# A change to a kernel

A Trainium2 kernel in raw Bass. Each change is traced through the code before it is run; then its result is given, and at the end why.

## The inputs

From the reference program:

~~~python
kernel_name = 'mk_flamingo_gated_d2_seqx_r4_17af46'
~~~

The reference program's inputs, by name, type and shape:

~~~text
x: float32 [8, 256, 512]
ctx_2048: float32 [8, 256, 512]
fside_S2_0: float32 [256]
mask_Bx1x2048_fk1: float32 [8, 1, 512]
g_xattn: float32 [2]
g_ffn: float32 [2]
L0_xattn_Wq: float32 [256, 256]
L0_xattn_bq: float32 [256]
L0_xattn_Wk: float32 [256, 256]
L0_xattn_bk: float32 [256]
L0_xattn_Wv: float32 [256, 256]
L0_xattn_bv: float32 [256]
L0_ffn_w_gate: float32 [2048, 512]
L0_ffn_w_up: float32 [2048, 512]
L0_ffn_w_down: float32 [512, 2048]
L1_xattn_k: float32 [32, 512]
L1_ffn_w_fc: float32 [2048, 512]
L1_ffn_w_proj: float32 [512, 2048]
~~~

## The kernel

This version passes the check below. Parts that the changes do not touch are left out, as marked.

~~~python
from contextlib import ExitStack
import concourse.bass as bass
from concourse import mybir
F32 = mybir.dt.float32
BF16 = mybir.dt.bfloat16
ALU = mybir.AluOpType
# ... lines 7 to 13 stand in the diff
CT = C // P
LT = L // P
ROWT = B * CT
HEADS, HD = 16, 16
UH = 8
NEG = 1.0e6
FF = 2048
# ... lines 21 to 35 left out
def ln_stats(core, r):
    LN_STEPS = ROWT + 7
    nc, X, mean, rstd = core.nc, core.X, core.mean, core.rstd
    with ExitStack() as free:
# ... lines 40 to 42 left out
        with nc.Block() as block:
            @block.vector
            def _(dve):
                if r == 0:
                    dve.wait_ge(core.x_loaded, 16)
                with dve.Fori(0, ROWT) as t:
                    nc.vector.bn_stats(st[:, bass.ds(t, 1), :], X[:, bass.ds(t, 1), :]).then_inc(stats_step, 1)
# ... lines 50 to 61 left out
                nc.vector.tensor_tensor(tmp[:, 3, :], tmp[:, 1, :], tmp[:, 2, :], ALU.add).then_inc(var_ready, 1)
                dve.wait_ge(std_ready, r + 1)
                nc.vector.reciprocal(rstd[:], tmp[:, 0, :]).then_inc(stats_step, 1)
                dve.wait_ge(stats_step, n[0] + 1)
            @block.scalar
            def _(act):
                act.wait_ge(var_ready, r + 1)
                nc.scalar.activation(tmp[:, 0, :], tmp[:, 3, :], ACT.Sqrt).then_inc(std_ready, 1)
def phase_setup(core, ctx, A):
    nc = core.nc
    with ExitStack() as free:
        def sb(name, shape, dt):
            return free.enter_context(nc.sbuf_tensor(name, shape, dt))
        def sem(name):
            return ctx.enter_context(nc.semaphore(name))
# ... lines 77 to 80 left out
        core.x_loaded = sem("x_loaded")
# ... lines 82 to 84 left out
        with nc.Block() as block:
            @block.sync
            def _(sp):
                sp.dma_start(m8[:, 0, :], A["mask"].rearrange("b a l -> (b a) l")).then_inc(m_loaded, 16)
                sp.dma_start(core.gates[:, 0:2], A["g_xattn"].unsqueeze(0).to_broadcast([P, 2])).then_inc(g_loaded, 16)
                sp.dma_start(core.gates[:, 2:4], A["g_ffn"].unsqueeze(0).to_broadcast([P, 2])).then_inc(g_loaded, 16)
                sp.dma_start(core.X[:], A["x"].rearrange("b (ct p) l -> p (b ct) l", p=P)).then_inc(core.x_loaded, 16)
                sp.dma_start(core.ident[:], A["ident"]).then_inc(c_loaded, 16)
                sp.wait_ge(rows_ready, 1)
                sp.dma_start(core.mask_q, rows8[:, 0]).then_inc(rows_stored, 16)
                sp.dma_start(core.mask_k, rows8[:, 1]).then_inc(rows_stored, 16)
                sp.wait_ge(rows_stored, 32)
                sp.wait_ge(c_loaded, 16)
                sp.wait_ge(core.x_loaded, 16)
            @block.scalar
            def _(act):
                act.wait_ge(g_loaded, 32)
                nc.scalar.activation(core.tanh_g[:], core.gates[:], ACT.Tanh).then_inc(tanh_done, 1)
                act.wait_ge(tanh_done, 1)
            @block.vector
            def _(dve):
# ... lines 106 to 114 left out
                for side in range(2):
                    src = m8[:, side, :]
# ... lines 117 to 126 left out
def phase_project(core, ctx, A):
    nc, X = core.nc, core.X
    with ExitStack() as free:
        def sb(name, shape, dt):
            return free.enter_context(nc.sbuf_tensor(name, shape, dt))
        def sem(name):
            return ctx.enter_context(nc.semaphore(name))
# ... lines 134 to 147 left out
        wsum = sb("w_sums_b", [P, 2, 3], F32)
# ... lines 149 to 155 left out
        w_loaded, s_loaded = sem("wqkv_loaded"), sem("small_loaded")
# ... lines 157 to 170 left out
        with nc.Block() as block:
            @block.sync
            def _(sp):
                for i, n in enumerate(("wqT", "wkT", "wvT")):
                    sp.dma_start(w[:, i], A[n].rearrange("(k p) o -> p k o", p=P)).then_inc(w_loaded, 16)
                sp.dma_start(bias[:, 0, :], A["bq"]).then_inc(s_loaded, 16)
                sp.dma_start(bias[:, 1, :], A["bk"]).then_inc(s_loaded, 16)
                sp.dma_start(bv[:], A["bv"].unsqueeze(0).to_broadcast([P, C])).then_inc(s_loaded, 16)
                sp.dma_start(ms[:], A["mask_cols"]).then_inc(s_loaded, 16)
# ... lines 180 to 212 left out
            def _(act):
                def pair(i, first):
                    for p in range(2):
# ... lines 216 to 234 left out
                        for s in range(2):
                            act.wait_ge(p3_ready, 4 * i + 2 * p + s + 1)
                            for j in range(3):
                                dst = (core.q_parts, core.k_parts)[s]
# ... lines 239 to 248 left out
            def _(pe):
                pe.wait_ge(w_loaded, 48)
# ... lines 251 to 276 left out
                pe.wait_ge(wrun_ready, B + 1)
                nc.tensor.matmul(ps[:, 0, 0:3], ones[:], wrun[:], start=True, stop=True).then_inc(wtot_ready, 1)
            @block.vector
            def _(dve):
# ... lines 281 to 284 left out
                def normalise(b, i, p, early):
                    for ct in range(CT):
                        if not early:
                            dve.wait_ge(q_done, 2 * i + p - 1)
                        nc.vector.tensor_scalar(xn[:, p, ct:ct + 1, :], X[:, bass.ds(CT * b + ct, 1), :],
                                                core.mean[:, bass.ds(CT * b + ct, 1)],
                                                core.rstd[:, bass.ds(CT * b + ct, 1)],
                                                ALU.subtract, ALU.mult).then_inc(xn_ready, 1)
                def add_sums(i, p, earliest):
# ... lines 294 to 296 left out
                    nc.vector.tensor_tensor(wrun[:], wrun[:], wsum[:, p, :], ALU.add).then_inc(wrun_ready, 1)
                def pair(i, first, last):
                    for p in range(2):
# ... lines 300 to 324 left out
                        for lt in range(LT):
                            dve.wait_ge(vt_ready, 8 * i + 4 * p + lt + 1)
# ... lines 327 to 345 left out
def phase_attention(core, ctx, A):
    nc, X = core.nc, core.X
    DW = UH * L // P
    with ExitStack() as free:
        def sb(name, shape, dt):
            return free.enter_context(nc.sbuf_tensor(name, shape, dt))
        def sem(name):
            return ctx.enter_context(nc.semaphore(name))
# ... lines 354 to 366 left out
        S = free.enter_context(nc.psum_tensor("ps_s", [P, 4, L], F32))
        M = free.enter_context(nc.psum_tensor("ps_m", [P, 2, L], F32))
        O = free.enter_context(nc.psum_tensor("ps_o", [P, L], F32))
        R = free.enter_context(nc.psum_tensor("ps_r", [P, L], F32))
# ... lines 371 to 383 left out
        inv_ready, w_ready, att_ready, x_updated = (sem(n) for n in ("inv_ready", "w_ready", "att_ready", "x_updated"))
# ... lines 385 to 400 left out
        with nc.Block() as block:
            @block.sync
            def _(sp):
                def load_unit(b, slot, h):
# ... lines 405 to 409 left out
                    for dst, src in ((Q, core.mask_q), (K, core.mask_k)):
                        s = src[bass.ds(b, 1)].rearrange("a r l -> r a l").to_broadcast([EXTRA, UH, L])
                        sp.dma_start(dst[MASK_ROW:MASK_ROW + EXTRA, slot], s).then_inc(qk_loaded[slot], 16)
                def load_batch(b, par):
                    sp.dma_start(V[:, par].rearrange("p a h d -> p (a h d)"),
                                 core.v_rows[bass.ds(b, 1)].rearrange("a p n -> p (a n)")).then_inc(v_loaded[par], 16)
# ... lines 416 to 450 left out
                def batch(b, par, first, last):
                    for h in range(2):
                        u = 2 * b + h
                        if not last:
# ... lines 455 to 457 left out
                            if h == 0 and not first:
                                sp.wait_ge(pv_step, 2 * STEPS * b)
                                sp.wait_ge(w_ready, 2 * b - 1)
                        if not (first and h == 0):
                            normalise(u - 1, 1 - h, b + h - 1)
                        if h == 0 and not last:
                            if not first:
                                sp.wait_ge(w_ready, 2 * b)
# ... lines 466 to 477 left out
            def _(pool):
# ... lines 479 to 481 left out
                def batch(b, par, first, last):
                    for h in range(2):
# ... lines 484 to 486 left out
                        nc.gpsimd.tensor_tensor(inv_all[:, h, :], inv_all[:, h, :], mb[:, par, :], ALU.mult)\
                            .then_inc(w_ready, 1)
                        pool.wait_ge(w_ready, 2 * b + h + 1)
# ... lines 490 to 609 left out
            def _(dve):
                def reduce_tile(v, h, tile):
                    dve.wait_ge(max_mm, TILES * v + tile + 1)
                    nc.vector.tensor_reduce(mneg[:, h, tile % LT, tile // LT:tile // LT + 1], M[:, tile % 2, :],
                                            AX.X, ALU.max, negate=True).then_inc(max_red, 1)
# ... lines 615 to 622 left out
                def invert(u, h, b):
                    dve.wait_ge(den_placed[h], 16 * (b + 1))
                    nc.vector.reciprocal(inv[:, h, :], den[:, h, :]).then_inc(inv_ready, 1)
# ... lines 626 to 667 left out
FP8_MAX = 448.0
GROUP = 8
NGRP = C // GROUP
def same(t, n):
    return isinstance(t, int) and t == n
def early(t):
    return isinstance(t, int) and t < 2
def over_tiles(eng, n, tile):
    tile(0, 0, True, False)
    tile(1, 1, False, False)
    with eng.Fori(1, n // 2 - 1) as i:
        tile(2 * i, 0, False, False)
        tile(2 * i + 1, 1, False, False)
    tile(n - 2, 0, False, False)
    tile(n - 1, 1, False, True)
def phase_bitlinear(core, ctx, A):
    nc, X = core.nc, core.X
    with ExitStack() as free:
        def sb(name, shape, dt):
            return free.enter_context(nc.sbuf_tensor(name, shape, dt))
        def sem(name):
            return ctx.enter_context(nc.semaphore(name))
# ... lines 690 to 693 left out
        h = sb("h_f", [P, 2, FF], F32)
        hq = sb("hq_f", [P, 2, FF], BF16)
# ... lines 696 to 698 left out
        G = free.enter_context(nc.psum_tensor("ps_g", [P, 2, 2, L], F32))
        XTP = free.enter_context(nc.psum_tensor("ps_xt", [P, 2 * L], BF16))
        HTP = free.enter_context(nc.psum_tensor("ps_ht", [P, 2, 2 * L], BF16))
        D = free.enter_context(nc.psum_tensor("ps_d", [P, L], F32))
        x_step, xq_ready, xt_done, xT_ready = sem("xf_step"), sem("xq_ready"), sem("xt_done"), sem("xT_ready")
        gu_done, sig_ready, h_ready, h_step, ha_ready, hq_ready = (sem(n) for n in (
            "gu_done", "sig_ready", "h_ready", "h_step", "ha_ready", "hq_ready"))
# ... lines 706 to 715 stand in the diff
                    pe.wait_ge(xq_ready, t + 1)
                    for lt in range(LT):
                        mm = nc.tensor.transpose(XTP[:, lt * P:(lt + 1) * P], xq[:, par, lt * P:(lt + 1) * P],
                                                 core.ident16[:])
                    mm.then_inc(xt_done, 1)
                def turn_h(t, par, first):
# ... lines 722 to 799 left out
            def _(dve):
                def col(par, c):
                    return sc[:, par, c:c + 1]
                def prepare(t, par, n):
# ... lines 804 to 811 left out
                    step(nc.vector.tensor_reduce(col(par, AMAX), xn[:, par, :], AX.X, ALU.max,
                                                 apply_absolute_value=True))
# ... lines 814 to 835 left out
                def chunk_max(t, par, c):
                    dve.wait_ge(h_ready, NCH * t + c + 1)
                    nc.vector.tensor_reduce(col(par, H0 + c), h[:, par, c * L:(c + 1) * L], AX.X, ALU.max,
                                            apply_absolute_value=True).then_inc(hmax_ready, 1)
# ... lines 840 to 848 left out
                def tile(t, par, first, last):
# ... lines 850 to 854 left out
                    for c in range(NCH):
                        dve.wait_ge(sig_ready, NCH * t + c + 1)
                        if c == 0 and not early(t):
# ... lines 858 to 860 left out
                        if c:
                            chunk_max(t, par, c - 1)
                        if c == 1 and not last:
                            if not first:
                                dve.wait_ge(xt_done, t)
                            prepare(t + 1, 1 - par, t + 1)
# ... lines 867 to 872 stand in the diff
                        update(t, par)
                over_tiles(dve, ROWT, tile)
def phase_longconv(core, ctx, A):
    nc, X = core.nc, core.X
    with ExitStack() as free:
        def sb(name, shape, dt):
            return free.enter_context(nc.sbuf_tensor(name, shape, dt))
        def sem(name):
# ... lines 881 to 909 stand in the diff
                    pe.wait_ge(xl_ready, t + 1)
                    if not early(t):
                        pe.wait_ge(vT_ready, t - 1)
                    for lt in range(LT):
                        mm = nc.tensor.transpose(Y[:, par, 0, lt * P:(lt + 1) * P], xn[:, par, lt * P:(lt + 1) * P],
                                                 core.ident[:])
                    mm.then_inc(vt_turned, 1)
                over_tiles(pe, ROWT, tile)
            @block.vector
            def _(dve):
                def tile(t, par, first, last):
                    if not early(t):
                        dve.wait_ge(vt_turned, t - 1)
                    nc.vector.tensor_scalar(xn[:, par:par + 1, :], X[:, bass.ds(t, 1), :],
                                            core.mean[:, bass.ds(t, 1)], core.rstd[:, bass.ds(t, 1)],
                                            ALU.subtract, ALU.mult).then_inc(xl_ready, 1)
                    if not first:
                        copy(t - 1, 1 - par)
                    if last:
                        copy(t, par)
                def copy(t, par):
                    dve.wait_ge(vt_turned, t + 1)
                    dst = vT[:].rearrange("p l b (ct c) -> p l (b ct) c", ct=CT)[:, :, bass.ds(t, 1), :]
# ... lines 933 to 958 stand in the diff
                def tile(g, par, first, last):
                    if not early(g):
# ... lines 961 to 986 stand in the diff
                                                  kv[:, par, m, :], start=(m == 0), stop=(m == lt))
                    mm.then_inc(y_done, 1)
                over_tiles(pe, NGRP, tile)
            @block.vector
# ... lines 991 to 1014 stand in the diff
            def _(pe):
# ... lines 1016 to 1022 stand in the diff
                                                 core.ident[:])
                    mm.then_inc(o_turned, 1)
                over_tiles(pe, ROWT, tile)
            @block.gpsimd
            def _(pool):
                def tile(t, par, first, last):
# ... lines 1029 to 1035 stand in the diff
            @block.vector
            def _(dve):
                nc.vector.memset(core.warm[:], 0.0).then_inc(start3, 1)
                def tile(t, par, first, last):
                    dve.wait_ge(o_turned, t + 1)
                    xt = X[:, bass.ds(t, 1), :]
                    nc.vector.scalar_tensor_tensor(xt, Y[:, par, 0:1, :], core.tanh_g[:, 1:2], xt, ALU.mult, ALU.add)\
                        .then_inc(xl_updated, 1)
                over_tiles(dve, ROWT, tile)
TWO20 = 2.0 ** 20
# ... lines 1046 to 1116 stand in the diff
    with ExitStack() as free:
        def sb(name, shape, dt):
            return free.enter_context(nc.sbuf_tensor(name, shape, dt))
        def sem(name):
            return ctx.enter_context(nc.semaphore(name))
        x8T = sb("x8T", [P, LT, ROWT * P], BF16)
        s = sb("s8", [P, 16], F32)
        MX, MA, SX, RX, RX20, C1, ZM, ZA, Z1, HM, HS, RH, RH20, CO = range(14)
        def col(c):
            return s[:, c:c + 1]
        abs_ready = sem("x8_abs")
        s_step, mx_ready, all_ready = sem("s8_step"), sem("x8_mx"), sem("x8_all")
        xn_ready, anchored, shifted, x8_ready, x8_turned, x8T_ready = (sem(n) for n in (
            "xn8_ready", "x8_anchored", "x8_shifted", "x8_ready", "x8_turned", "x8T_ready"))
        with ExitStack() as early_bufs:
            xn = early_bufs.enter_context(nc.sbuf_tensor("xn8", [P, ROWT, L], F32))
            anchor = early_bufs.enter_context(nc.sbuf_tensor("x8_anchor", [P, ROWT, L], F32))
# ... lines 1134 to 1136 left out
            with nc.Block() as block:
                @block.scalar
                def _(act):
                    act.wait_ge(xn_ready, ROWT)
                    for q in range(4):
                        nc.scalar.activation(anchor[:, 4 * q:4 * q + 4, :], xn[:, 4 * q:4 * q + 4, :], ACT.Abs)\
                            .then_inc(abs_ready, 1)
                @block.gpsimd
                def _(pool):
                    pool.wait_ge(mx_ready, 1)
                    nc.gpsimd.partition_all_reduce(col(MA), col(MX), P, bass.bass_isa.ReduceOp.max)\
                        .then_inc(all_ready, 1)
                @block.tensor
                def _(pe):
                    def tile(t, par, first, last):
                        pe.wait_ge(x8_ready, t + 1)
                        if not early(t):
                            pe.wait_ge(x8T_ready, t - 1)
                        for lt in range(LT):
                            mm = nc.tensor.transpose(TP[:, par, lt * P:(lt + 1) * P], x8[:, par, lt * P:(lt + 1) * P],
                                                     core.ident16[:])
                        mm.then_inc(x8_turned, 1)
                    over_tiles(pe, ROWT, tile)
                @block.vector
                def _(dve):
                    with dve.Fori(0, ROWT) as t:
                        nc.vector.tensor_scalar(xn[:, bass.ds(t, 1), :], X[:, bass.ds(t, 1), :],
                                                core.mean[:, bass.ds(t, 1)], core.rstd[:, bass.ds(t, 1)],
                                                ALU.subtract, ALU.mult).then_inc(xn_ready, 1)
                    dve.wait_ge(xn_ready, ROWT)
                    nc.vector.tensor_reduce(col(MX), xn[:], AX.XY, ALU.max, apply_absolute_value=True)\
                        .then_inc(mx_ready, 1)
                    dve.wait_ge(all_ready, 1)
# ... lines 1170 to 1178 left out
                    dve.wait_ge(abs_ready, 4)
                    def tile(t, par, first, last):
                        an = anchor[:, bass.ds(t, 1), :]
                        nc.vector.tensor_scalar(an, an, col(RX20), FLOOR8, ALU.mult, ALU.max).then_inc(anchored, 1)
                        if not first:
                            copy(t - 1, 1 - par)
                        dve.wait_ge(anchored, t + 1)
                        nc.vector.scalar_tensor_tensor(sh[:, par:par + 1, :], xn[:, bass.ds(t, 1), :], col(RX),
                                                       an, ALU.mult, ALU.add).then_inc(shifted, 1)
                        dve.wait_ge(shifted, t + 1)
# ... lines 1189 to 1192 left out
                    def copy(t, par):
                        dve.wait_ge(x8_turned, t + 1)
                        dst = x8T[:].rearrange("p l (t r) -> p l t r", r=P)[:, :, bass.ds(t, 1), :]
# ... lines 1196 to 1198 left out
                    dve.wait_ge(x8T_ready, ROWT)
# ... lines 1200 to 1215 left out
        with nc.Block() as block:
            @block.gpsimd
            def _(pool):
                pool.wait_ge(zm_ready, 1)
                nc.gpsimd.partition_all_reduce(col(ZA), col(ZM), P, bass.bass_isa.ReduceOp.max).then_inc(z_all, 1)
            @block.tensor
            def _(pe):
                def chunk(rc, first):
                    for ot in range(KT):
                        if not (first and ot < RING):
                            pe.wait_ge(z_reduced, KT * rc + ot - RING + 1)
                        hidden(rc, ot).then_inc(z_done, 1)
                over_chunks(pe, chunk)
            @block.vector
            def _(dve):
# ... lines 1231 to 1242 left out
                nc.vector.tensor_reduce(col(ZM), mx[:, 1, :], AX.X, ALU.max).then_inc(zm_ready, 1)
# ... lines 1244 to 1258 left out
        anchor = sb("y_anchor", [P, RING, L], F32)
# ... lines 1260 to 1265 left out
        with nc.Block() as block:
# ... lines 1267 to 1290 left out
            def _(act):
                def chunk(rc, first):
                    for ot in range(KT):
                        n = KT * rc + ot
                        act.wait_ge(f_done, n + 1)
                        nc.scalar.activation(rl[:, ot % RING, :], F[:, ot % RING, :], ACT.Relu, scale=col(C1))\
                            .then_inc(relu_done, 1)
                        act.wait_ge(relu_done, n + 1)
                        if not (first and ot < RING):
                            act.wait_ge(y_shifted, n - RING + 1)
                        nc.scalar.activation(y[:, ot % RING, :], rl[:, ot % RING, :], ACT.Square).then_inc(y_ready, 1)
                over_chunks(act, chunk)
            @block.vector
            def _(dve):
# ... lines 1305 to 1310 left out
                def chunk(rc, first):
                    for ot in range(KT):
# ... lines 1313 to 1320 left out
                        nc.vector.scalar_tensor_tensor(sh[:, q, :], y[:, q, :], col(RH), anchor[:, q, :], ALU.mult,
                                                       ALU.add).then_inc(y_shifted, 1)
# ... lines 1323 to 1327 left out
            def _(pool):
                def chunk(rc, first):
                    for ot in range(KT):
                        n = KT * rc + ot
                        q = ot % RING
                        pool.wait_ge(y_shifted, n + 1)
                        if not (first and ot < RING):
                            pool.wait_ge(h8_used, n - RING + 1)
                        nc.gpsimd.tensor_tensor(h8[:, q, :], sh[:, q, :], anchor[:, q, :], ALU.subtract)\
                            .then_inc(h8_ready, 1)
                over_chunks(pool, chunk)
            @block.sync
            def _(sp):
                def chunk(rc, first):
                    sp.wait_ge(x_final, 4 * rc + 4)
                    sp.dma_start(out[bass.ds(2 * rc, 2)].rearrange("b (ct p) l -> p (b ct) l", p=P),
                                 X[:, bass.ds(4 * rc, 4), :]).then_inc(out_stored, 16)
                over_chunks(sp, chunk)
                sp.wait_ge(out_stored, 16 * NRC)
def build(nc, A, out):
    core = Core()
    core.nc = nc
    core.q_parts = nc.dram_tensor("q_parts", (B, 3, C, L), BF16, kind="Internal").ap()
    core.k_parts = nc.dram_tensor("k_parts", (B, 3, C, L), BF16, kind="Internal").ap()
    core.v_rows = nc.dram_tensor("v_rows", (B, P, LT * HEADS * 32), F32, kind="Internal").ap()
    core.den_rows = nc.dram_tensor("den_rows", (2, UH, L), F32, kind="Internal").ap()
    core.inv_rows = nc.dram_tensor("inv_rows", (2, UH, L), F32, kind="Internal").ap()
    core.mask_q = nc.dram_tensor("mask_q", (B, EXTRA, L), BF16, kind="Internal").ap()
    core.mask_k = nc.dram_tensor("mask_k", (B, EXTRA, L), BF16, kind="Internal").ap()
    with ExitStack() as ctx:
        def sb(name, shape, dt):
            return ctx.enter_context(nc.sbuf_tensor(name, shape, dt))
        core.X = sb("X", [P, ROWT, L], F32)
        core.mean = sb("mean", [P, ROWT], F32)
        core.rstd = sb("rstd", [P, ROWT], F32)
        core.gates = sb("gates", [P, 4], F32)
        core.tanh_g = sb("tanh_g", [P, 4], F32)
        core.ident = sb("ident_sb", [P, P], F32)
        core.ident16 = sb("ident16", [P, P], BF16)
        core.warm = sb("warm", [P, 1], F32)
        core.w_scale = sb("w_scale", [P, 3], F32)
        core.w_recip = sb("w_recip", [P, 3], F32)
        core.magic = sb("magic", [P, 1], F32)
        core.down_gain = sb("down_gain", [P, 1], F32)
        core.w8_scale = sb("w8_scale", [P, 2], F32)
        core.w8_max = sb("w8_max", [P, 2], F32)
        core.stats_step, core.var_ready, core.std_ready = (ctx.enter_context(nc.semaphore(n)) for n in (
            "stats_step", "var_ready", "std_ready"))
        phase_setup(core, ctx, A)
        ln_stats(core, 0)
        phase_project(core, ctx, A)
# ... lines 1379 to 1405 stand in the diff
    from concourse.bass_utils import run_bass_kernel_spmd
    def arr(name):
        return np.ascontiguousarray(inputs[name])
    def columns(v):
        return np.ascontiguousarray(v.reshape(CT, P).T)
    def chunks(*names):
        w = [inputs[n].T.reshape(-1, P, inputs[n].shape[0]).transpose(1, 0, 2).reshape(P, -1, L) for n in names]
        return np.ascontiguousarray(np.stack(w, axis=2).transpose(1, 0, 2, 3))
    eye = np.eye(P, dtype=np.float32)
    kpad = np.pad(inputs["L1_xattn_k"], ((0, 0), (P - 1, 0)))
    toeplitz = np.stack([kpad[:, P - 1 - m:P - 1 - m + L] for m in range(P)], axis=1)
    arrays = {
        "x": arr("x"), "ctx": arr("ctx_2048"), "mask": arr("mask_Bx1x2048_fk1"), "g_xattn": arr("g_xattn"),
        "g_ffn": arr("g_ffn"), "bq": columns(inputs["L0_xattn_bq"]), "bk": columns(inputs["L0_xattn_bk"]),
        "mask_cols": np.ascontiguousarray(inputs["mask_Bx1x2048_fk1"].reshape(B, LT, P).transpose(2, 0, 1)), "bv": arr("L0_xattn_bv"),
# ... lines 1421 to 1428 stand in the diff
    }
    nc = bacc.Bacc("TRN2", target_bir_lowering=False, num_devices=1)
    A = {n: nc.dram_tensor("in_" + n, a.shape, mybir.dt.from_np(a.dtype), kind="ExternalInput").ap()
         for n, a in arrays.items()}
    out = nc.dram_tensor("out", (B, C, L), F32, kind="ExternalOutput").ap()
    build(nc, A, out)
    r = run_bass_kernel_spmd(nc, [{"in_" + n: a for n, a in arrays.items()}], core_ids=[0])
    return r.results[0]["out"]
~~~

## The check

Each version is built for the chip and then run in the instruction-level simulator with its race detector on. The run must end, and the outputs must be finite and agree with the reference within bounds. A version can fail by a data race, a semaphore race, a deadlock, NaN or inf, wrong values, a read of memory that it has not written, or a refusal by the build. The simulator fills memory that was never written with NaN and refuses most reads of bytes that still belong to an earlier tile.

## Change 1, to the kernel above

~~~diff
--- before.py
+++ after.py
@@ -7,7 +7,6 @@
 ACT = mybir.ActivationFunctionType
 AX = mybir.AxisListType
 P = 128
-UPTO = 4
 B = 8
 C = 256
 L = 512
@@ -706,10 +705,22 @@
         ht_done, hT_ready, down_done, xf_updated, scales_ready = (sem(n) for n in (
             "ht_done", "hT_ready", "down_done", "xf_updated", "scales_ready"))
         xf_start, hmax_ready = sem("xf_start"), sem("hmax_ready")
+        w8c = sb("w8_sweep1", [P, 2, 2, L], F32)
+        w8m = sb("w8_max_t", [P, 2, 2], F32)
+        w8c_loaded = [sem(f"w8c_loaded{i}") for i in range(2)]
+        w8m_ready, w8_run = sem("w8m_ready"), sem("w8_run")
         wg = core.w3[:, 0]
         wu = core.w3[:, 1]
         wd = core.w3[:, 2].rearrange("p a b -> p (a b)").rearrange("p (k o) -> p k o", k=KT)
         with nc.Block() as block:
+            @block.sync
+            def _(sp):
+                def tile(t, par, first, last):
+                    if not early(t):
+                        sp.wait_ge(w8m_ready, t - 1)
+                    sp.dma_start(w8c[:, par], A["w8"][bass.ds(2 * t, 2)].rearrange("m p l -> p m l"))\
+                        .then_inc(w8c_loaded[par], 16)
+                over_tiles(sp, ROWT, tile)
             @block.tensor
             def _(pe):
                 def turn_x(t, par):
@@ -867,6 +878,14 @@
                         if c == 2 and not early(t):
                             update(t - 2, par)
                     chunk_max(t, par, NCH - 1)
+                    dve.wait_ge(w8c_loaded[par], 8 * (t - par) + 16)
+                    nc.vector.tensor_reduce(w8m[:, par, :], w8c[:, par], AX.X, ALU.max, apply_absolute_value=True)\
+                        .then_inc(w8m_ready, 1)
+                    dve.wait_ge(w8m_ready, t + 1)
+                    if not first:
+                        dve.wait_ge(w8_run, t)
+                    nc.vector.tensor_tensor(core.w8_max[:], w8m[:, par, :] if first else core.w8_max[:],
+                                            w8m[:, par, :], ALU.max).then_inc(w8_run, 1)
                     if last:
                         update(t - 1, 1 - par)
                         quantise(t, par, t)
@@ -881,29 +900,45 @@
             return ctx.enter_context(nc.semaphore(name))
         cT = sb("ctxT_sb", [P, LT, B, C], F32)
         vT = sb("vT", [P, LT, B, C], F32)
-        oT = sb("oT", [P, LT, B, C], F32)
         biasr = sb("bias_rows", [P, C], F32)
-        wsum = sb("wsum", [P, LT, B, NGRP], F32)
         xn = sb("xn_l", [P, 2, L], F32)
         T = sb("toeplitz_sb", [P, 2, L], F32)
         kv = sb("kv", [P, 2, LT, L], F32)
-        z = sb("z", [P, LT, L], F32)
-        red = sb("red", [P, LT, B * GROUP], F32)
+        z = sb("z", [P, LT * B, GROUP, GROUP], F32)
+        red = sb("red", [P, LT * B, GROUP], F32)
+        gate = sb("gate", [P, 2, LT * B, GROUP], F32)
+        skip = sb("skip", [P, LT * B], F32)
+        skip_j = sb("skip_j", [P, LT * B, GROUP], F32)
+        w8f = sb("w8_f32", [P, 2, L], F32)
+        w8a = sb("w8_anchor", [P, 2, L], F32)
+        w8s = sb("w8_s", [P, 3, 2], F32)
+        MA, RC, R20 = range(3)
         Y = free.enter_context(nc.psum_tensor("ps_y", [P, 2, LT, L], F32))
         cT_loaded, bias_loaded, xl_ready, vt_turned, vT_ready = (sem(n) for n in (
             "cT_loaded", "bias_loaded", "xl_ready", "vt_turned", "vT_ready"))
-        skip_step = sem("skip_step")
         T_loaded = [sem(f"T_loaded{i}") for i in range(2)]
         kv_ready, y_done, z_ready, red_ready, o_ready = (sem(n) for n in (
             "kv_ready", "y_done", "z_ready", "red_ready", "o_ready"))
         o_turned, xl_updated = sem("o_turned"), sem("xl_updated")
         start2, start3, o_copied = sem("start2"), sem("start3"), sem("o_copied")
+        gate_ready, gain_ready, skip_ready, skipj_ready = (sem(n) for n in (
+            "gate_ready", "gain_ready", "skip_ready", "skipj_ready"))
+        w8_all, w8_step = sem("w8_all"), sem("w8_scale_step")
+        w8f_loaded = [sem(f"w8f_loaded{i}") for i in range(2)]
+        w8_abs, w8_anchored, w8_shifted, w8_ready = (sem(n) for n in (
+            "w8_abs", "w8_anchored", "w8_shifted", "w8_ready"))
         with nc.Block() as block:
             @block.sync
             def _(sp):
                 for lt in range(LT):
                     sp.dma_start(cT[:, lt], A["ctxT"][lt * P:(lt + 1) * P]).then_inc(cT_loaded, 16)
                 sp.dma_start(biasr[:], A["fside"].unsqueeze(0).to_broadcast([P, C])).then_inc(bias_loaded, 16)
+                sp.wait_ge(cT_loaded, 16 * LT)
+                sp.wait_ge(bias_loaded, 16)
+            @block.gpsimd
+            def _(pool):
+                nc.gpsimd.partition_all_reduce(w8s[:, MA, :], core.w8_max[:], P, bass.bass_isa.ReduceOp.max)\
+                    .then_inc(w8_all, 1)
             @block.tensor
             def _(pe):
                 def tile(t, par, first, last):
@@ -933,26 +968,19 @@
                     nc.vector.tensor_scalar(dst, Y[:, par, 0:1, :].rearrange("p a (l c) -> p l a c", l=LT), 1.0, None,
                                             ALU.mult).then_inc(vT_ready, 1)
                 over_tiles(dve, ROWT, tile)
-                dve.wait_ge(cT_loaded, 16 * LT)
-                dve.wait_ge(bias_loaded, 16)
+                dve.wait_ge(w8_all, 1)
+                nc.vector.tensor_scalar(core.w8_scale[:], w8s[:, MA, :], 1.0 / FP8_MAX, SCALE_MIN,
+                                        ALU.mult, ALU.max).then_inc(w8_step, 1)
+                dve.wait_ge(w8_step, 1)
+                nc.vector.reciprocal(w8s[:, RC, :], core.w8_scale[:]).then_inc(w8_step, 1)
+                dve.wait_ge(w8_step, 2)
+                nc.vector.tensor_scalar(w8s[:, R20, :], w8s[:, RC, :], TWO20, None, ALU.mult).then_inc(w8_step, 1)
+                dve.wait_ge(w8_step, 3)
                 dve.wait_ge(vT_ready, ROWT)
-                nc.vector.tensor_tensor(oT[:], cT[:], vT[:], ALU.mult).then_inc(skip_step, 1)
-                dve.wait_ge(skip_step, 1)
-                flat = oT[:].rearrange("p l b c -> p (l b) c")
-                nc.vector.tensor_tensor(flat, flat, biasr[:].unsqueeze(1).to_broadcast([P, LT * B, C]), ALU.mult)\
-                    .then_inc(skip_step, 1)
-                dve.wait_ge(skip_step, 2)
-                nc.vector.tensor_reduce(wsum[:], oT[:].rearrange("p l b (g i) -> p l b g i", i=GROUP), AX.X, ALU.add)\
-                    .then_inc(skip_step, 1)
-                dve.wait_ge(skip_step, 3)
-                g2 = wsum[:].rearrange("p l b g -> p (l b g)").unsqueeze(2).to_broadcast([P, LT * B * NGRP, GROUP])
-                nc.vector.tensor_tensor(oT[:].rearrange("p l b (g i) -> p (l b g) i", i=GROUP),
-                                        cT[:].rearrange("p l b (g i) -> p (l b g) i", i=GROUP), g2, ALU.mult)\
-                    .then_inc(skip_step, 1)
-                dve.wait_ge(skip_step, 4)
-        def group(x, lt, g):
-            return x[:, lt].rearrange("p b (g i) -> p b g i", i=GROUP)[:, :, bass.ds(g, 1), :]\
-                .rearrange("p b a i -> p b (a i)")
+        def group(x, g):
+            return x[:].rearrange("p l b (g i) -> p (l b) g i", i=GROUP)[:, :, bass.ds(g, 1), :]\
+                .rearrange("p n a i -> p n (a i)")
+        ALL = [P, LT * B, GROUP, GROUP]
         with nc.Block() as block:
             @block.sync
             def _(sp):
@@ -961,26 +989,46 @@
                         sp.wait_ge(y_done, g - 1)
                     sp.dma_start(T[:, par:par + 1, :], A["toeplitz"][bass.ds(g, 1)].rearrange("a p l -> p a l"))\
                         .then_inc(T_loaded[par], 16)
+                    if not early(g):
+                        sp.wait_ge(w8_ready, g - 1)
+                    sp.dma_start(w8f[:, par:par + 1, :], A["w8"][bass.ds(g, 1)].rearrange("a p l -> p a l"))\
+                        .then_inc(w8f_loaded[par], 16)
                 over_tiles(sp, NGRP, tile)
+            @block.scalar
+            def _(act):
+                def tile(g, par, first, last):
+                    act.wait_ge(w8f_loaded[par], 8 * (g - par) + 16)
+                    if not early(g):
+                        act.wait_ge(w8_ready, g - 1)
+                    nc.scalar.activation(w8a[:, par, :], w8f[:, par, :], ACT.Abs).then_inc(w8_abs, 1)
+                over_tiles(act, NGRP, tile)
             @block.gpsimd
             def _(pool):
+                def weights(g, par):
+                    pool.wait_ge(w8_shifted, g + 1)
+                    pool.wait_ge(start2, 1)
+                    dst = core.w8[:, par].rearrange("p a b -> p (a b)")[:, bass.ds((L // 2) * (g - par), L)]
+                    nc.gpsimd.tensor_tensor(dst, w8f[:, par, :], w8a[:, par, :], ALU.subtract).then_inc(w8_ready, 1)
                 def tile(g, par, first, last):
                     if not early(g):
                         pool.wait_ge(y_done, g - 1)
                     pool.wait_ge(start2, 1)
-                    for lt in range(LT):
-                        v_i = group(vT, lt, g).unsqueeze(3).to_broadcast([P, B, GROUP, GROUP])
-                        x_j = group(cT, lt, g).unsqueeze(2).to_broadcast([P, B, GROUP, GROUP])
-                        nc.gpsimd.tensor_tensor(kv[:, par, lt].rearrange("p (b i j) -> p b i j", b=B, i=GROUP),
-                                                v_i, x_j, ALU.mult).then_inc(kv_ready, 1)
+                    nc.gpsimd.tensor_tensor(kv[:, par].rearrange("p l (b i j) -> p (l b) i j", b=B, i=GROUP),
+                                            group(vT, g).unsqueeze(3).to_broadcast(ALL),
+                                            group(cT, g).unsqueeze(2).to_broadcast(ALL), ALU.mult)\
+                        .then_inc(kv_ready, 1)
+                    if not first:
+                        weights(g - 1, 1 - par)
+                    if last:
+                        weights(g, par)
                 over_tiles(pool, NGRP, tile)
             @block.tensor
             def _(pe):
                 def tile(g, par, first, last):
                     pe.wait_ge(T_loaded[par], 8 * (g - par) + 16)
                     if not early(g):
-                        pe.wait_ge(z_ready, LT * (g - 1))
-                    pe.wait_ge(kv_ready, LT * (g + 1))
+                        pe.wait_ge(z_ready, g - 1)
+                    pe.wait_ge(kv_ready, g + 1)
                     for lt in range(LT):
                         for m in range(lt + 1):
                             mm = nc.tensor.matmul(Y[:, par, lt, :], T[:, par, (lt - m) * P:(lt - m + 1) * P],
@@ -991,24 +1039,41 @@
             def _(dve):
                 nc.vector.memset(core.warm[:], 0.0).then_inc(start2, 1)
                 def tile(g, par, first, last):
+                    if not first:
+                        dve.wait_ge(gain_ready, g)
+                    nc.vector.tensor_tensor(gate[:, 0], group(vT, g), group(cT, g), ALU.mult).then_inc(gate_ready, 1)
+                    dve.wait_ge(w8_abs, g + 1)
+                    nc.vector.tensor_scalar(w8a[:, par, :], w8a[:, par, :], w8s[:, R20, par:par + 1], FLOOR8,
+                                            ALU.mult, ALU.max).then_inc(w8_anchored, 1)
+                    dve.wait_ge(gate_ready, g + 1)
+                    bias_i = biasr[:, bass.ds(GROUP * g, GROUP)].unsqueeze(1).to_broadcast([P, LT * B, GROUP])
+                    if not first:
+                        dve.wait_ge(skip_ready, g)
+                    nc.vector.tensor_tensor(gate[:, 1], gate[:, 0], bias_i, ALU.mult).then_inc(gain_ready, 1)
+                    dve.wait_ge(w8_anchored, g + 1)
+                    nc.vector.scalar_tensor_tensor(w8f[:, par, :], w8f[:, par, :], w8s[:, RC, par:par + 1],
+                                                   w8a[:, par, :], ALU.mult, ALU.add).then_inc(w8_shifted, 1)
+                    dve.wait_ge(gain_ready, g + 1)
+                    if not first:
+                        dve.wait_ge(skipj_ready, g)
+                    nc.vector.tensor_reduce(skip[:], gate[:, 1], AX.X, ALU.add).then_inc(skip_ready, 1)
                     dve.wait_ge(y_done, g + 1)
-                    for lt in range(LT):
-                        if lt == 0 and not first:
-                            dve.wait_ge(red_ready, g)
-                        x_i = group(cT, lt, g).unsqueeze(3).to_broadcast([P, B, GROUP, GROUP])
-                        dst = z[:, lt].rearrange("p (b j i) -> p b i j", b=B, j=GROUP)
-                        nc.vector.tensor_tensor(dst, Y[:, par, lt].rearrange("p (b i j) -> p b i j", b=B, i=GROUP),
-                                                x_i, ALU.mult).then_inc(z_ready, 1)
-                    dve.wait_ge(z_ready, LT * (g + 1))
                     if not first:
-                        dve.wait_ge(o_ready, LT * g)
-                    nc.vector.tensor_reduce(red[:], z[:].rearrange("p l (n i) -> p l n i", i=GROUP), AX.X, ALU.add)\
+                        dve.wait_ge(red_ready, g)
+                    nc.vector.tensor_tensor(z[:], Y[:, par].rearrange("p l (b i j) -> p (l b) i j", b=B, i=GROUP),
+                                            group(cT, g).unsqueeze(3).to_broadcast(ALL), ALU.mult).then_inc(z_ready, 1)
+                    dve.wait_ge(skip_ready, g + 1)
+                    if not first:
+                        dve.wait_ge(o_ready, g)
+                    nc.vector.tensor_tensor(skip_j[:], group(cT, g),
+                                            skip[:].unsqueeze(2).to_broadcast([P, LT * B, GROUP]), ALU.mult)\
+                        .then_inc(skipj_ready, 1)
+                    dve.wait_ge(z_ready, g + 1)
+                    nc.vector.tensor_reduce(red[:], z[:].rearrange("p n i j -> p n j i"), AX.X, ALU.add)\
                         .then_inc(red_ready, 1)
                     dve.wait_ge(red_ready, g + 1)
-                    for lt in range(LT):
-                        o = group(oT, lt, g)
-                        nc.vector.tensor_tensor(o, o, red[:, lt].rearrange("p (b j) -> p b j", b=B), ALU.add)\
-                            .then_inc(o_ready, 1)
+                    dve.wait_ge(skipj_ready, g + 1)
+                    nc.vector.tensor_tensor(group(vT, g), red[:], skip_j[:], ALU.add).then_inc(o_ready, 1)
                 over_tiles(dve, NGRP, tile)
         with nc.Block() as block:
             @block.tensor
@@ -1016,7 +1081,6 @@
                 def tile(t, par, first, last):
                     if not early(t):
                         pe.wait_ge(xl_updated, t - 1)
-                    src = oT[:].rearrange("p l b (ct c) -> p l (b ct) c", ct=CT)
                     pe.wait_ge(o_copied, t + 1)
                     for lt in range(LT):
                         mm = nc.tensor.transpose(Y[:, par, 0, lt * P:(lt + 1) * P], kv[:, par, 0, lt * P:(lt + 1) * P],
@@ -1029,7 +1093,7 @@
                     if not early(t):
                         pool.wait_ge(o_turned, t - 1)
                     pool.wait_ge(start3, 1)
-                    src = oT[:].rearrange("p l b (ct c) -> p l (b ct) c", ct=CT)[:, :, bass.ds(t, 1), :]
+                    src = vT[:].rearrange("p l b (ct c) -> p l (b ct) c", ct=CT)[:, :, bass.ds(t, 1), :]
                     nc.gpsimd.tensor_copy(kv[:, par, 0:1].rearrange("p a (l c) -> p l a c", l=LT), src)\
                         .then_inc(o_copied, 1)
                 over_tiles(pool, ROWT, tile)
@@ -1046,71 +1110,6 @@
 FLOOR8 = 1.5 * 2.0 ** 14
 SCALE_MIN = 1e-6
 RING = 4
-def phase_fp8_weights(core, ctx, A):
-    nc = core.nc
-    with ExitStack() as free:
-        def sb(name, shape, dt):
-            return free.enter_context(nc.sbuf_tensor(name, shape, dt))
-        def sem(name):
-            return ctx.enter_context(nc.semaphore(name))
-        w = sb("w8_f32", [P, 2, 4, FF], F32)
-        anchor = sb("w8_anchor", [P, 2, FF], F32)
-        s = sb("w8_s", [P, 2, 4], F32)
-        MX, MA, RC, R20 = range(4)
-        w_loaded = [sem(f"w8_loaded{i}") for i in range(2)]
-        mx_ready, all_ready, scale_step = sem("w8_mx"), sem("w8_all"), sem("w8_scale_step")
-        anchored, shifted, w_ready = sem("w8_anchored"), sem("w8_shifted"), sem("w8_ready")
-        abs_ready = sem("w8_abs")
-        with nc.Block() as block:
-            @block.sync
-            def _(sp):
-                for m, n in enumerate(("w_fcT", "w_projT")):
-                    src = A[n].rearrange("(k p) o -> p k o", p=P)
-                    dst = w[:, m].rearrange("p a b -> p (a b)").rearrange("p (k o) -> p k o", k=src.shape[1])
-                    sp.dma_start(dst, src).then_inc(w_loaded[m], 16)
-            @block.scalar
-            def _(act):
-                for m in range(2):
-                    act.wait_ge(w_loaded[m], 16)
-                    for k in range(4):
-                        n = 4 * m + k
-                        if n >= 2:
-                            act.wait_ge(w_ready, n - 1)
-                        nc.scalar.activation(anchor[:, k % 2, :], w[:, m, k, :], ACT.Abs).then_inc(abs_ready, 1)
-            @block.gpsimd
-            def _(pool):
-                for m in range(2):
-                    pool.wait_ge(mx_ready, m + 1)
-                    nc.gpsimd.partition_all_reduce(s[:, m, MA:MA + 1], s[:, m, MX:MX + 1], P,
-                                                   bass.bass_isa.ReduceOp.max).then_inc(all_ready, 1)
-                    for k in range(4):
-                        pool.wait_ge(shifted, 4 * m + k + 1)
-                        nc.gpsimd.tensor_tensor(core.w8[:, m, k, :], w[:, m, k, :], anchor[:, k % 2, :], ALU.subtract)\
-                            .then_inc(w_ready, 1)
-                pool.wait_ge(w_ready, 8)
-            @block.vector
-            def _(dve):
-                for m in range(2):
-                    dve.wait_ge(w_loaded[m], 16)
-                    nc.vector.tensor_reduce(s[:, m, MX:MX + 1], w[:, m], AX.XY, ALU.max, apply_absolute_value=True)\
-                        .then_inc(mx_ready, 1)
-                    dve.wait_ge(all_ready, m + 1)
-                    nc.vector.tensor_scalar(core.w8_scale[:, m:m + 1], s[:, m, MA:MA + 1], 1.0 / FP8_MAX, SCALE_MIN,
-                                            ALU.mult, ALU.max).then_inc(scale_step, 1)
-                    dve.wait_ge(scale_step, 3 * m + 1)
-                    nc.vector.reciprocal(s[:, m, RC:RC + 1], core.w8_scale[:, m:m + 1]).then_inc(scale_step, 1)
-                    dve.wait_ge(scale_step, 3 * m + 2)
-                    nc.vector.tensor_scalar(s[:, m, R20:R20 + 1], s[:, m, RC:RC + 1], TWO20, None, ALU.mult)\
-                        .then_inc(scale_step, 1)
-                    dve.wait_ge(scale_step, 3 * m + 3)
-                    for k in range(4):
-                        n = 4 * m + k
-                        dve.wait_ge(abs_ready, n + 1)
-                        nc.vector.tensor_scalar(anchor[:, k % 2, :], anchor[:, k % 2, :], s[:, m, R20:R20 + 1], FLOOR8,
-                                                ALU.mult, ALU.max).then_inc(anchored, 1)
-                        dve.wait_ge(anchored, n + 1)
-                        nc.vector.scalar_tensor_tensor(w[:, m, k, :], w[:, m, k, :], s[:, m, RC:RC + 1],
-                                                       anchor[:, k % 2, :], ALU.mult, ALU.add).then_inc(shifted, 1)
 def phase_fp8_layer(core, ctx, A, out):
     nc, X = core.nc, core.X
     NRC = ROWT // 4
@@ -1379,27 +1378,13 @@
         with ExitStack() as ffn:
             core.w3 = ffn.enter_context(nc.sbuf_tensor("w3", [P, 3, 4, FF], BF16))
             phase_attention(core, ctx, A)
-            if UPTO >= 2:
-                ln_stats(core, 1)
-                phase_bitlinear(core, ctx, A)
-        if UPTO >= 3:
-            ln_stats(core, 2)
-            phase_longconv(core, ctx, A)
-        if UPTO >= 4:
-            core.w8 = sb("w8", [P, 2, 4, FF], BF16)
-            ln_stats(core, 3)
-            phase_fp8_weights(core, ctx, A)
-            phase_fp8_layer(core, ctx, A, out)
-            return
-        store_out(core, ctx, out)
-def store_out(core, ctx, out):
-    nc = core.nc
-    stored = ctx.enter_context(nc.semaphore("stored"))
-    with nc.Block() as block:
-        @block.sync
-        def _(sp):
-            sp.dma_start(out.rearrange("b (ct p) l -> p (b ct) l", p=P), core.X[:]).then_inc(stored, 16)
-            sp.wait_ge(stored, 16)
+            ln_stats(core, 1)
+            phase_bitlinear(core, ctx, A)
+        ln_stats(core, 2)
+        core.w8 = sb("w8", [P, 2, 4, FF], BF16)
+        phase_longconv(core, ctx, A)
+        ln_stats(core, 3)
+        phase_fp8_layer(core, ctx, A, out)
 def kernel(**inputs):
     import numpy as np
     import concourse.bacc as bacc
@@ -1421,8 +1406,7 @@
         "wqT": np.ascontiguousarray(inputs["L0_xattn_Wq"].T), "wkT": np.ascontiguousarray(inputs["L0_xattn_Wk"].T),
         "wvT": np.ascontiguousarray(inputs["L0_xattn_Wv"].T),
         "w3": chunks("L0_ffn_w_gate", "L0_ffn_w_up", "L0_ffn_w_down"),
-        "w_fcT": np.ascontiguousarray(inputs["L1_ffn_w_fc"].T),
-        "w_projT": np.ascontiguousarray(inputs["L1_ffn_w_proj"].T),
+        "w8": np.ascontiguousarray(chunks("L1_ffn_w_fc", "L1_ffn_w_proj").transpose(0, 2, 1, 3).reshape(-1, P, L)),
         "ctxT": np.ascontiguousarray(inputs["ctx_2048"].transpose(2, 0, 1)),
         "fside": arr("fside_S2_0"), "toeplitz": toeplitz,
         "ident": eye,
~~~

### Trace

**Step 1. Hunks.**
- Module: `UPTO` goes.
- Bitlinear: adds `w8c` [P,2,2,L], `w8m` [P,2,2], four semaphores, an SP loop loading `A["w8"]`, and a DVE running max into `core.w8_max`.
- Longconv buffers: `oT` and `wsum` go; `z`, `red` are reshaped; `gate`, `skip`, `skip_j`, `w8f`, `w8a`, `w8s` and their semaphores arrive.
- Longconv block 1: the `cT`/`biasr` waits move from DVE to SP; Pool reduces `core.w8_max`; DVE makes the scales.
- Block 2: SP and ACT weight streams; one Pool product per group plus `weights`; PE counts change from LT per group to one; the DVE tile is rewritten, with output into `vT`.
- Block 3: the source becomes `vT`.
- `phase_fp8_weights` and `store_out` go; `core.w8` is allocated earlier; the host array `w8` replaces two arrays.

**Step 2. Host layout.** `chunks` gives (16, P, 2, L); `.transpose(0, 2, 1, 3)` and the reshape give (32, P, L), row 2c+m. Bitlinear tile t takes `bass.ds(2 * t, 2)`, both matrices of chunk t, for t = 0..15: 32 rows. In longconv row g has m = par and c = (g-par)/2; `(L // 2) * (g - par)` is 512c. At g=31 this is 7680, ending at 8192 = 4·2048. The old `(k p) o -> p k o` layout flattens to the same columns for both matrices.

**Step 3. Is the bitlinear stream ordered?** The wait `8 * (t - par) + 16` gives 16, 16, 32, 32 and, at t=15, 128; each slot semaphore gets eight loads. SP reloads the slot at t=2 after `w8m_ready` ≥ 1, the reduce of tile 0, which itself waited for the full load. DVE waits `w8m_ready` t+1 and `w8_run` t before the max. The first trip reads `w8m` twice, so unwritten `w8_max` is never read. Rewriting `w8m` at t=2 follows the t=1 wait on `w8_run` ≥ 1. SP never waits on anything DVE produces after needing that load, so no cycle forms.

**Step 4. Is `w8_max` complete for Pool?** Pool reads it without a semaphore. Between the last `w8_run` write and that read stands `ln_stats(core, 2)`, whose DVE ends with `dve.wait_ge(stats_step, n[0] + 1)` on a later instruction of the same queue, which the Trainium skill's PSUM page calls strict FIFO; the block boundary follows. `core.tanh_g` already crosses from ACT to DVE by such a boundary.

**Step 5. Moved waits.** Pool and DVE read `cT` in block 2, and DVE reads `biasr`. SP now holds block 1 open with `sp.wait_ge(cT_loaded, 16 * LT)` and the bias wait. All four loads reach 64, so the boundary plus this wait covers them. For `vT`, DVE keeps `vT_ready` ROWT, and Pool has `start2`. The three scale steps are each waited, the last by `w8_step` 3.

**Step 6. Block 2 weights.** At g=0 ACT waits 16 and writes `w8a[0]`; DVE waits `w8_abs` 1, anchors, waits `w8_anchored` 1, shifts `w8f`; Pool in tile 1 waits `w8_shifted` 1 and subtracts, making `w8_ready` 1. At g=2 SP and ACT both wait `w8_ready` ≥ 1, so neither overwrites slot 0 early. At g=31 Pool does `weights(30,0)` then `weights(31,1)`: 32 increments. The scale column `par` equals m.

**Step 7. Block 2 DVE reuse.** For g=5: `gate[:,0]` waits `gain_ready` 5, its last reader; `gate[:,1]` waits `skip_ready` 5; `skip` waits `skipj_ready` 5; `z` waits `red_ready` 5; `skip_j` and `red` both follow `o_ready` 5. Reads after writes wait g+1 = 6 on `gate_ready`, `gain_ready`, `skip_ready`, `z_ready`, `red_ready`, `skipj_ready`. Each semaphore gets one increment per group, so first and last trips (1 and 32) match.

**Step 8. Does writing the result into `vT` destroy an input?** Group 5 is read by DVE (`gate_ready` waited) and by Pool. The write follows `z_ready` 6, hence `y_done` 6, hence `kv_ready` 6, Pool's completed read. Pool may meanwhile read group 6: columns 48..55 against 40..47, disjoint though interleaved with stride 256.

**Step 9. Arithmetic and shapes.** `kv` holds v_i·x_j. `z[n,i,j]` is Y·x_i, and the view `p n j i` reduces over i, leaving `red[n,j]`, as the old transposed store did. `skip_j` is x_j times the sum of v·x·bias, the old `wsum` term. Operands have at most three free dimensions; (l b) merges since strides are 512 and 64 in Y, 2048 and 256 in `vT`. The DVE read spans four PSUM banks; the Trainium skill's advanced details allow several banks in one instruction. Only one tensor input is from PSUM, and Pool touches SBUF only.

**Step 10. PE.** At g=2 it waits `z_ready` 1, when Y slot 0 has been read. PE writes four banks of one slot while DVE reads the other four. `kv[par]` is rewritten after `y_done` g-1.

**Step 11. Is there a cycle?** DVE tile g needs `kv_ready` g+1. Pool reaches that product after `weights(g-2)`, which needs DVE's shift of g-2, already done. ACT at g needs `w8_ready` g-1 from Pool tile g-1, which needs `y_done` g-2 and `w8_shifted` g-1. SP's next Toeplitz load sits behind the same count. All point backward. Last tile: `weights(31)` needs the DVE shift of 31, which precedes DVE's `y_done` wait.

**Step 12. Tail.** `pool.wait_ge(w_ready, 8)` is gone. Block 3's Pool copies come later on that queue, and PE waits on `o_copied`; a later copy complete on all cores means each core finished its `w8` share. Block 3 copying `vT` waits `start3`, a DVE memset behind the last output write.

**Step 13. Space and names.** Longconv is 111,768 bytes; with X 32,768, `w8` 32,768 and small constants the sum is about 180,000, well below 208 KiB. Bitlinear grows by about 8 KiB; its total cannot be formed from the printed lines. `w8_anchor` and `w8_s` are now defined once. Whether hidden bitlinear lines define another SP body is left out.

**Step 14. Weighing.** No printed line yields a fault. The riskiest new access is the in-place `group(vT, g)` write, closed by `dve.wait_ge(z_ready, g + 1)` behind `kv_ready`; next is Pool's `cT` read, closed by SP's waits at block 1's end. The forecast is a pass.

Verdict before the run: it passes the check (chance of passing: 83 in 100).

### Result

The version passed the check.

## Why change 1 passed

A near version failed with a data race:

~~~text
RaceCondition: Single-core race (core 0)
WRITE(w8_f32) without proper synchronization with prior op READ(w8_f32) which is Pool instruction #81, but this WRITE is only synchronized with Pool instructions through #79. The current op is SDMA packets on HWDGE queue of SP (qSPDynamicHW) engines 0,1,2,3,4,5,6,7,8,9,10,11,12,13,14,15 (#480 on engine 0).
Prior Instruction I-6779 :  PL TensorTensor wait:S[start2]>=1 out=[dt.bfloat16@w8_set:[[16384, 128], [1, 512]]] in=[dt.float32@w8_f32_set:[[1024, 128], [1, 512]], dt.float32@w8_anchor_set:[[1024, 128], [1, 512]]] op=AluOpType.subtract  update:S[w8_ready]++1
[cut]
~~~

From that version to this one:

~~~diff
--- before.py
+++ after.py
@@ -8,5 +8,4 @@
 AX = mybir.AxisListType
 P = 128
-UPTO = 4
 B = 8
 C = 256
@@ -992,5 +991,5 @@
                         .then_inc(T_loaded[par], 16)
                     if not early(g):
-                        sp.wait_ge(w8_shifted, g - 1)
+                        sp.wait_ge(w8_ready, g - 1)
                     sp.dma_start(w8f[:, par:par + 1, :], A["w8"][bass.ds(g, 1)].rearrange("a p l -> p a l"))\
                         .then_inc(w8f_loaded[par], 16)
@@ -1380,24 +1379,11 @@
             core.w3 = ffn.enter_context(nc.sbuf_tensor("w3", [P, 3, 4, FF], BF16))
             phase_attention(core, ctx, A)
-            if UPTO >= 2:
-                ln_stats(core, 1)
-                phase_bitlinear(core, ctx, A)
-        if UPTO >= 3:
-            ln_stats(core, 2)
-            core.w8 = sb("w8", [P, 2, 4, FF], BF16)
-            phase_longconv(core, ctx, A)
-        if UPTO >= 4:
-            ln_stats(core, 3)
-            phase_fp8_layer(core, ctx, A, out)
-            return
-        store_out(core, ctx, out)
-def store_out(core, ctx, out):
-    nc = core.nc
-    stored = ctx.enter_context(nc.semaphore("stored"))
-    with nc.Block() as block:
-        @block.sync
-        def _(sp):
-            sp.dma_start(out.rearrange("b (ct p) l -> p (b ct) l", p=P), core.X[:]).then_inc(stored, 16)
-            sp.wait_ge(stored, 16)
+            ln_stats(core, 1)
+            phase_bitlinear(core, ctx, A)
+        ln_stats(core, 2)
+        core.w8 = sb("w8", [P, 2, 4, FF], BF16)
+        phase_longconv(core, ctx, A)
+        ln_stats(core, 3)
+        phase_fp8_layer(core, ctx, A, out)
 def kernel(**inputs):
     import numpy as np
~~~

The new weight stream was the most exposed place. SP reloads `w8f[:, par:par + 1, :]` for group g while the slot still serves group g-2. Group g-2 has four kinds of access there: ACT's Abs read, DVE's in-place scale-and-add counted by `w8_shifted`, Pool's `subtract` read counted by `w8_ready`, and the load itself.

Pool's subtract is the last user, and this version makes SP wait for it: `sp.wait_ge(w8_ready, g - 1)`. At g=2 that is count 1, the subtract of group 0.

The near version waited on `w8_shifted` instead. That count says DVE has written the slot, not that Pool has read it. The message names the pair: an SP-queue DMA WRITE of `w8_f32` against a READ by Pool instruction #81, whose printed form is the `subtract` with `update:S[w8_ready]++1`, while the DMA was ordered only through Pool #79.

The code decides the rule: the load must wait for a count that shows the slot's last reader complete, here `w8_ready`. The message confirms it, and the DMA page says that waits happen on the issuing sequencer. ACT's `act.wait_ge(w8_ready, g - 1)` protects `w8a`, but does not hold SP's DMA.

The trace in hindsight. The forecast was right. Step 6 decided it: SP and ACT both wait `w8_ready` ≥ 1 at g=2, so neither overwrites slot 0 before Pool's subtract. The recounts hold: 32 rows, waits of 16 to 128 in the bitlinear sweep, 32 increments of `w8_ready`, and 111,768 bytes for longconv.

Steps 4 and 12 lean on inference: strict FIFO gives issue order, and the VectorE page does not make DRAIN a visibility fence. The pass shows that the checker accepts the `core.w8_max` hand-over and the `start3` ordering; it settles nothing for a chip. It also settles step 13's doubts about bitlinear space and a left-out SP body.

To carry over: when weight preparation is streamed through a double-buffered slot used by several engines, list every access of the slot and check that the reloading DMA waits for a count that shows the last reader complete, not only for that of an in-place write before it.
